# DLRM forward: embedding lookups, pairwise feature products and a top MLP

A Trainium2 kernel in raw Bass, and a series of changes to it. Each change is traced through the code, then its result is given.

Eleven small tables, in six groups, are looked up by matmuls of one-hot ids against the high and low parts of each table, accumulated in `gram_ps` through `hot_bank`; the other tables, and table 0 for the first 256 samples, are fetched by indirect DMA on the gpsimd queue and turned by the tensor engine through `turn_ps`. The scalar engine copies both kinds into `features_t` with `place_hot` and `place_pass`. For nine pieces of the batch, `products` writes feature products to alternating halves of `gram_ps`, the scalar and vector engines copy them into `pairs` by quadrant, and `fold` merges the two halves of `pairs`. Four tiles of 128 samples then go through layer 1, a relu, layer 2 and a weighted sum. All engines are ordered by counting semaphores such as `placed`, `hot_placed`, `gram_done`, `pairs_act`, `pairs_dve`, `folded` and `layer1_out`.

## The inputs

The reference program's inputs, by name, type and shape:

~~~text
r_dense_features: float32 [512, 128]
ids: int32 [512, 26]
tbl_0: float32 [1250, 128]
tbl_1: float32 [1000, 128]
tbl_2: float32 [1250, 128]
tbl_3: float32 [1250, 128]
tbl_4: float32 [12500, 128]
tbl_5: float32 [1250, 128]
tbl_6: float32 [125000, 128]
tbl_7: float32 [1000, 128]
tbl_8: float32 [12500, 128]
tbl_9: float32 [1250, 128]
tbl_10: float32 [1250, 128]
tbl_11: float32 [1250, 128]
tbl_12: float32 [12500, 128]
tbl_13: float32 [1000, 128]
tbl_14: float32 [12500, 128]
tbl_15: float32 [12500, 128]
tbl_16: float32 [1000, 128]
tbl_17: float32 [12500, 128]
tbl_18: float32 [1250, 128]
tbl_19: float32 [1000, 128]
tbl_20: float32 [1250, 128]
tbl_21: float32 [1000, 128]
tbl_22: float32 [12500, 128]
tbl_23: float32 [1000, 128]
tbl_24: float32 [1250, 128]
tbl_25: float32 [1000, 128]
W_top1: float32 [607, 512]
b_top1: float32 [512]
W_top2: float32 [512, 256]
b_top2: float32 [256]
W_top3: float32 [256, 1]
~~~

## The kernel

This version passes the check below.

~~~python
from contextlib import ExitStack
import numpy as np
import concourse.bass as bass
from concourse import mybir
F32 = mybir.dt.float32
F32R = mybir.dt.float32r
I32 = mybir.dt.int32
I16 = mybir.dt.int16
ALU = mybir.AluOpType
ACT = mybir.ActivationFunctionType
TABLES = 26
FEATURES = TABLES + 1
SLOTS = 32
COLUMNS = 14
PAIR_PARTS = 4
HOT_GROUPS = ((1, 7), (2, 3), (13, 16), (19, 21), (23, 25), (0,))
GROUP_PARTS = (8, 10, 8, 8, 8, 10)
LATE = 256
HOT = tuple(i for group in HOT_GROUPS for i in group)
HOT_PARTS = tuple(parts for group, parts in zip(HOT_GROUPS, GROUP_PARTS) for i in group)
GATHERED = tuple(i for i in range(TABLES) if i not in HOT)
PIECE_PARTS = 4
def group_cuts(g):
    if g == 0:
        return ((0, 2), (2, 2), (4, 4))
    return tuple((c, min(PIECE_PARTS, GROUP_PARTS[g] - c)) for c in range(0, GROUP_PARTS[g], PIECE_PARTS))
PIECES_HOT = [(g, t, c, count) for g in range(len(HOT_GROUPS)) for c, count in group_cuts(g) for t in range(len(HOT_GROUPS[g]))]
PARTS = [(g, c) for g in range(len(HOT_GROUPS)) for c in range(GROUP_PARTS[g])]
UNIT, BLOCK = 32, 64
TOGETHER = 4
UNITS_PER_TILE = 4
GROUPS = 3
SINGLE = len(GATHERED) - GROUPS * TOGETHER
PASSES = 1 + UNITS_PER_TILE
GATHERS = 1 + SINGLE + UNITS_PER_TILE * GROUPS
TURN_BEHIND = {(1, 1): 0, (1, 5): 1, (1, 9): 2, (2, 3): 3, (2, 7): 4, (3, 3): 5, (3, 7): 6, (4, 3): 7, (4, 7): 8, (5, 9): 9}
LOW_BEHIND = ((0, 0), (0, 0), (0, 1), (0, 2), (0, 3), (0, 4), (0, 7), (1, 0), (1, 2), (1, 3), (1, 4), (1, 6), (1, 7), (1, 8), (2, 0), (2, 2), (2, 5), (2, 7), (3, 0), (3, 2), (3, 5), (3, 7), (4, 0), (4, 2), (4, 5), (4, 7), (5, 3))
DIRECT = 6
WARM = (4, 3)
FEATURE_OF = (0, *(1 + i for i in HOT), *(1 + i for i in GATHERED))
def pair_places():
    for k in range(4):
        for g in range(SLOTS):
            for i in range(PAIR_PARTS):
                c = 4 * i + k
                if g >= FEATURES or c >= COLUMNS:
                    yield 32 * k + g, i, None, False
                elif c + 1 <= g <= c + 13:
                    yield 32 * k + g, i, (c, g), False
                elif c + COLUMNS < FEATURES and g != c + COLUMNS:
                    yield 32 * k + g, i, (min(g, c + COLUMNS), max(g, c + COLUMNS)), True
                else:
                    yield 32 * k + g, i, None, False
FREE_ROWS = ((27, 5, 0, 4), (59, 5, 0, 4), (91, 5, 0, 3), (64, 64, 3, 1), (123, 5, 0, 3))
def dense_places():
    return [(p, i) for row, rows, part, parts in FREE_ROWS for i in range(part, part + parts) for p in range(row, row + rows)]
def pieces():
    whole = [(n * BLOCK, BLOCK) for n in range(7)]
    return whole + [(7 * BLOCK, UNIT), (7 * BLOCK + UNIT, UNIT)]
PIECES = pieces()
def sample_order():
    return [first + (2 * h + a) * (size // 4) + q for first, size in PIECES for q in range(size // 4) for a in range(2) for h in range(2)]
def pieces_through(sample):
    return sum(first + count <= sample for first, count in PIECES)
def pass_of(u):
    return PASSES * (u // UNITS_PER_TILE) + 1 + u % UNITS_PER_TILE
def dlrm_program(nc, ids, gathered_tables, hot_ids, hot_tables, dense_t, dense_f, w_pairs, w_dense, w2, columns, last_rows, late_rows, y):
    dim, batch = dense_f.shape
    P = 128
    tiles, units, blocks = batch // P, batch // UNIT, batch // BLOCK
    tile_blocks, quads = P // BLOCK, BLOCK // 4
    hidden1, hidden2 = w_pairs.shape[2], w2.shape[1]
    n1, n2 = hidden1 // P, hidden2 // P
    n_hot, n_groups, n_pieces = len(HOT), len(HOT_GROUPS), len(PIECES_HOT)
    piece_ring, ids_ring, rows_ring, hot_ring = 8, 3, 9, 8
    passes = tiles * PASSES
    widest = max(GROUPS, SINGLE + 1)
    assert hidden1 == 512 and 1 + n_hot + len(GATHERED) == FEATURES
    with ExitStack() as ctx:
        def sbuf(name, shape, dt=F32):
            return ctx.enter_context(nc.sbuf_tensor(name, shape, dt))
        def psum(name, shape):
            return ctx.enter_context(nc.psum_tensor(name, shape, F32))
        def sem(name):
            return ctx.enter_context(nc.semaphore(name))
        ids_sb = sbuf("ids_sb", [P, tiles + 1, GATHERS], I32)
        row_at = sbuf("row_at", [P, tiles, GATHERS], I32)
        rows = sbuf("rows", [P, rows_ring, widest, dim])
        dense_sb = sbuf("dense_sb", [P, batch])
        features_t = sbuf("features_t", [P, batch // 2, SLOTS, 2])
        pairs = sbuf("pairs", [P, 2, 2, PAIR_PARTS, P])
        late_sb = sbuf("late_sb", [P, PAIR_PARTS], I32)
        w_pairs_sb = sbuf("w_pairs_sb", [P, PAIR_PARTS, hidden1])
        w_dense_sb = sbuf("w_dense_sb", [P, 2, hidden1])
        w2_sb = sbuf("w2_sb", [P, n1, hidden2])
        b1_sb = sbuf("b1_sb", [P, n1])
        last_rows_sb = sbuf("last_rows_sb", [P, 2, hidden2])
        hidden1_t = sbuf("hidden1_t", [P, n1, P])
        biased2 = sbuf("biased2", [P, hidden2])
        weighed2 = sbuf("weighed2", [P, 2, hidden2])
        ones = sbuf("ones", [1, P])
        y_columns = sbuf("y_columns", [P, tiles])
        y_rows = sbuf("y_rows", [tiles, P])
        ident = sbuf("ident", [P, P])
        row_ids = sbuf("row_ids", [P, 2, max(GROUP_PARTS)])
        hot_ids_sb = sbuf("hot_ids_sb", [P, ids_ring, 2, batch], I16)
        table_sb = sbuf("table_sb", [P, piece_ring, PIECE_PARTS * dim])
        table_hi = sbuf("table_hi", [P, piece_ring, PIECE_PARTS * dim], F32R)
        table_lo = sbuf("table_lo", [P, piece_ring, PIECE_PARTS * dim], F32R)
        one_hot = sbuf("one_hot", [P, hot_ring, 2, batch], F32R)
        turn_ps = psum("turn_ps", [P, 2, 512])
        gram_ps = psum("gram_ps", [P, 2, quads, 2 * SLOTS])
        layer1_ps = psum("layer1_ps", [P, 512])
        layer2_ps = psum("layer2_ps", [P, 512])
        first_ids_in, ids_in, dense_in, rows_found = sem("first_ids_in"), sem("ids_in"), sem("dense_in"), sem("rows_found")
        second_hot_ids_in = sem("second_hot_ids_in")
        hot_ids_in = [sem(f"hot_ids_in{g}") for g in range(n_groups)]
        piece_in = [sem(f"piece_in{q}") for q in range(n_pieces)]
        weights_in, pair_weights_in, dense_weights_in = sem("weights_in"), sem("pair_weights_in"), sem("dense_weights_in")
        w_summed, w_joined = sem("w_summed"), sem("w_joined")
        slots_zeroed, pairs_zeroed = sem("slots_zeroed"), sem("pairs_zeroed")
        ones_made = sem("ones_made")
        ident_zeroed, ident_made, row_ids_made = sem("ident_zeroed"), sem("ident_made"), sem("row_ids_made")
        hi_made, hi_banked, lo_made, one_hot_made = sem("hi_made"), sem("hi_banked"), sem("lo_made"), sem("one_hot_made")
        first_one_hot_made = sem("first_one_hot_made")
        part_used, hot_placed = sem("part_used"), sem("hot_placed")
        dense_joined = [sem(f"dense_joined{t}") for t in range(tiles)]
        rows_in = [sem(f"rows_in{p}") for p in range(passes)]
        last_rows_in = sem("last_rows_in")
        turned, placed = sem("turned"), sem("placed")
        dense_placed = sem("dense_placed")
        gram_done, pairs_act, pairs_dve, folded = sem("gram_done"), sem("pairs_act"), sem("pairs_dve"), sem("folded")
        layer1_done, layer1_out = sem("layer1_done"), sem("layer1_out")
        layer2_done, layer2_biased = sem("layer2_done"), sem("layer2_biased")
        y_out, y_turned, y_copied, y_stored = sem("y_out"), sem("y_turned"), sem("y_copied"), sem("y_stored")
        n_other_loads = 4
        n_w_runs = sum(d == 0 or dense_places()[d - 1] != (p - 1, i) for d, (p, i) in enumerate(dense_places()[:dim]))
        first_gathered = 1 + n_hot
        def samples_of(p):
            t, h = p // PASSES, p % PASSES - 1
            return (t * P, P) if h < 0 else (t * P + h * UNIT, UNIT)
        def early(p):
            return p // PASSES * P < LATE
        def gathers_of(p):
            return SINGLE + early(p) if p % PASSES == 0 else GROUPS
        def tables_of(p):
            return SINGLE + early(p) if p % PASSES == 0 else GROUPS * TOGETHER
        def pass_columns(p):
            first, size = samples_of(p)
            at = first_gathered - early(p) if size == P else first_gathered + SINGLE
            return features_t[:, first // 2:(first + size) // 2, at:at + tables_of(p), :]
        def turned_pass(p):
            first, size = samples_of(p)
            return turn_ps[:, p % 2, 0:tables_of(p) * size].rearrange("p (s b two) -> p b s two", two=2, b=size // 2)
        last_turned = turn_ps[:, passes % 2, 0:UNIT * TOGETHER]
        def pair_block(n, j, k):
            count = len(range(k, COLUMNS, 4))
            first, size = PIECES[n]
            nq = size // 4
            b = first % P + nq * j
            at = FEATURES * (j % 2)
            src = gram_ps[32 * j:32 * j + FEATURES, n % 2, 0:nq, at:at + 2 * COLUMNS].rearrange("p q (h c) -> p h c q", h=2)
            return pairs[32 * k:32 * k + FEATURES, first // P % 2, :, 0:count, b:b + nq], src[:, :, k:k + 4 * (count - 1) + 1:4, :]
        def quadrants_of_act(n):
            return (0, 1)
        def hot_bank(g, t):
            return gram_ps[:, g % 2, t * quads // 2:(t + 1) * quads // 2, :].rearrange("p q c -> p (q c)")
        hi_banks = [layer1_ps[:, :], layer2_ps[:, :]]
        def row_id(g, c):
            return row_ids[:, int(GROUP_PARTS[g] == max(GROUP_PARTS)), c:c + 1]
        def first_sample(g):
            return LATE if g == n_groups - 1 else 0
        def tables_through(g):
            return sum(len(group) for group in HOT_GROUPS[:g + 1])
        def hot_table(g, t):
            return tables_through(g) - len(HOT_GROUPS[g]) + t
        def parts_through(g, c):
            return PARTS.index((g, c)) + 1
        def piece_uses(q):
            g, t, first, count = PIECES_HOT[q]
            return parts_through(g, first + count - 1)
        def pieces_of(g):
            return [q for q, piece in enumerate(PIECES_HOT) if piece[0] == g]
        def piece_columns(of, q, c=None):
            g, t, first, count = PIECES_HOT[q]
            span = slice(0, count * dim) if c is None else slice((c - first) * dim, (c - first + 1) * dim)
            return of[:, q % piece_ring, span]
        def piece_with(g, t, c):
            return [q for q, (pg, pt, first, count) in enumerate(PIECES_HOT) if (pg, pt) == (g, t) and first <= c < first + count][0]
        def one_hot_at(g, c):
            return one_hot[:, PARTS.index((g, c)) % hot_ring, :, :]
        layer1_at = [layer1_ps[:, m * P:(m + 1) * P] for m in range(n1)]
        layer2_at = [layer2_ps[:, h * hidden2:(h + 1) * hidden2] for h in range(2)]
        spare = gram_ps[:, 1, quads // 2:quads // 2 + 2, :].rearrange("p q c -> p (q c)")
        last_layer1_at = [layer1_ps[:, 0:P], turn_ps[:, 0, 0:P], turn_ps[:, 1, 0:P], spare]
        y_rows_at = layer1_ps[0:tiles, P:2 * P]
        def piece_in_memory(q):
            g, t, first, count = PIECES_HOT[q]
            at = (sum(HOT_PARTS[:hot_table(g, t)]) + first) * dim
            return hot_tables[:, at:at + count * dim]
        with nc.Block() as block:
            @block.sync
            def _(sp):
                def load_hot_ids(g):
                    first, size = hot_table(g, 0), len(HOT_GROUPS[g])
                    if g >= ids_ring:
                        sp.wait_ge(one_hot_made, parts_through(g - ids_ring, GROUP_PARTS[g - ids_ring] - 1))
                    sp.dma_start(hot_ids_sb[:, g % ids_ring, 0:size, first_sample(g):], hot_ids[:, first:first + size, first_sample(g):]).then_inc(hot_ids_in[g], 16)
                def load_piece(q):
                    if q >= piece_ring:
                        sp.wait_ge(lo_made, q - piece_ring + 1)
                    sp.dma_start(piece_columns(table_sb, q), piece_in_memory(q)).then_inc(piece_in[q], 16)
                sp.dma_start(ids_sb[:, 0:2, :], ids[:, 0:2, :]).then_inc(first_ids_in, 16)
                for q in pieces_of(0):
                    load_piece(q)
                for g in range(1, n_groups):
                    load_hot_ids(g)
                    for q in pieces_of(g):
                        load_piece(q)
                    if g == 1:
                        sp.dma_start(ids_sb[:, 2:, :], ids[:, 2:, :]).then_inc(ids_in, 16)
                    if g == 3:
                        sp.dma_start(w_dense_sb[:, :, :], w_dense).then_inc(dense_weights_in, 16)
                        sp.dma_start(dense_sb[:, :], dense_f).then_inc(dense_in, 16)
                        sp.dma_start(w_pairs_sb[:, :, :], w_pairs).then_inc(pair_weights_in, 16)
                sp.dma_start(w2_sb[:, :, :], w2.rearrange("(c p) n -> p c n", p=P)).then_inc(weights_in, 16)
                sp.dma_start(last_rows_sb[:, :, :], last_rows.broadcast_to([P, 2, hidden2])).then_inc(weights_in, 16)
                sp.dma_start(b1_sb[:, :], columns).then_inc(weights_in, 16)
                sp.dma_start(late_sb[:, :], late_rows).then_inc(weights_in, 16)
                def join_dense(t):
                    at = 0
                    for row, rows_, part, parts in FREE_ROWS:
                        sp.dma_start(pairs[row:row + rows_, t % 2, 0, part:part + parts, :],
                                     dense_t[at:at + rows_ * parts, t * P:(t + 1) * P].rearrange("(i r) b -> r i b", i=parts)
                                     ).then_inc(dense_joined[t], 16)
                        at += rows_ * parts
                sp.wait_ge(w_summed, 1)
                sp.wait_ge(pair_weights_in, 16)
                for d, (p, i) in enumerate(dense_places()[:dim]):
                    if d == 0 or dense_places()[d - 1] != (p - 1, i):
                        run = 1
                        while d + run < dim and dense_places()[d + run] == (p + run, i):
                            run += 1
                        sp.dma_start(w_pairs_sb[p:p + run, i, :], w_dense_sb[d:d + run, 0, :]).then_inc(w_joined, 16)
                sp.wait_ge(pairs_zeroed, 2)
                join_dense(0)
                join_dense(1)
                for t in range(tiles - 2):
                    sp.wait_ge(layer1_done, (t + 1) * n1)
                    join_dense(t + 2)
                sp.wait_ge(y_copied, 1)
                sp.dma_start(y.rearrange("(t p) o -> t (p o)", p=P), y_rows[:, :]).then_inc(y_stored, 16)
                sp.wait_ge(y_stored, 16)
            @block.gpsimd
            def _(pool):
                nc.gpsimd.memset(ident[:, :], 0.0).then_inc(ident_zeroed, 1)
                for kind, parts in enumerate((min(GROUP_PARTS), max(GROUP_PARTS))):
                    nc.gpsimd.iota(row_ids[:, kind, 0:parts], pattern=[[1, parts]], base=0, channel_multiplier=parts,
                                   allow_small_or_imprecise_dtypes=True).then_inc(row_ids_made, 1)
                pool.wait_ge(ident_zeroed, 1)
                nc.gpsimd.affine_select(out=ident[:, :], in_=ident[:, :], compare_op=ALU.not_equal, fill=1.0,
                                        base=0, pattern=[[-1, P]], channel_multiplier=1).then_inc(ident_made, 1)
                nc.gpsimd.memset(features_t[:, batch // 4:, FEATURES:SLOTS, :], 0.0).then_inc(slots_zeroed, 1)
                nc.gpsimd.memset(pairs[:, 1, 1, :, :], 0.0).then_inc(pairs_zeroed, 1)
                for t in range(tiles):
                    if t > 0:
                        pool.wait_ge(rows_found, 2)
                    for h in range(PASSES):
                        p = PASSES * t + h
                        if p >= rows_ring:
                            pool.wait_ge(turned, p - rows_ring + 1)
                        for m in range(gathers_of(p)):
                            at = m + (not early(p)) if h == 0 else 1 + SINGLE + (h - 1) * GROUPS + m
                            if (p, m) == (0, 0):
                                pool.wait_ge(first_ids_in, 16)
                                found = ids_sb[:, 1, 0:1]
                            else:
                                if (p, m) == (0, 1):
                                    pool.wait_ge(rows_found, 1)
                                found = row_at[:, t, at:at + 1]
                            pool.indirect_dma_start(rows[:, p % rows_ring, m, :], None, gathered_tables,
                                                    bass.IndirectOffsetOnAxis(ap=found, axis=0)
                                                    ).then_inc(last_rows_in if t == tiles - 1 and at == GATHERS - 1
                                                               else rows_in[p], 16)
            @block.scalar
            def _(act):
                act.dma_start(hot_ids_sb[:, 0, 0:1, :], hot_ids[:, 0:1, :]).then_inc(hot_ids_in[0], 16)
                act.dma_start(hot_ids_sb[:, 0, 1:2, :], hot_ids[:, 1:2, :]).then_inc(second_hot_ids_in, 16)
                def place_pass(p):
                    act.wait_ge(turned, p + 1)
                    act.copy(pass_columns(p), turned_pass(p)).then_inc(placed, 1)
                def place_last_pass():
                    p, most = passes - 1, TOGETHER * (GROUPS - 1)
                    act.wait_ge(turned, p + 1)
                    act.copy(pass_columns(p)[:, :, 0:most, :], turned_pass(p)[:, :, 0:most, :]).then_inc(placed, 1)
                    act.wait_ge(turned, p + 2)
                    act.copy(pass_columns(p)[:, :, most:, :], last_turned.rearrange("p (s b two) -> p b s two", two=2, s=TOGETHER)).then_inc(placed, 1)
                def split(these):
                    for q in these:
                        act.wait_ge(piece_in[q], 16)
                        if q >= piece_ring:
                            act.wait_ge(part_used, piece_uses(q - piece_ring))
                        nc.scalar.activation(piece_columns(table_hi, q), piece_columns(table_sb, q), ACT.Copy).then_inc(hi_made, 1)
                    for q in these:
                        if q < DIRECT:
                            continue
                        if q >= DIRECT + 2:
                            act.wait_ge(lo_made, q - 1)
                        act.wait_ge(hi_made, q + 1)
                        nc.scalar.activation(hi_banks[q % 2][:, 0:PIECES_HOT[q][3] * dim], piece_columns(table_hi, q).bitcast(F32),
                                             ACT.Copy).then_inc(hi_banked, 1)
                def place_hot(g):
                    act.wait_ge(part_used, parts_through(g, GROUP_PARTS[g] - 1))
                    first = first_sample(g)
                    for t in range(len(HOT_GROUPS[g])):
                        act.copy(features_t[:, first // 2:batch // 2, 1 + hot_table(g, t), :],
                                 hot_bank(g, t)[:, first:batch].rearrange("p (b two) -> p b two", two=2)).then_inc(hot_placed, 1)
                turn_in = {place: p for place, p in TURN_BEHIND.items()}
                for q in pieces_of(0):
                    split([q])
                split(pieces_of(1)[0:1])
                split(pieces_of(1)[1:2])
                split(pieces_of(1)[2:4])
                place_hot(0)
                place_pass(turn_in[1, 1])
                split(pieces_of(1)[4:])
                split(pieces_of(2)[:2])
                place_pass(turn_in[1, 5])
                split(pieces_of(2)[2:])
                place_pass(turn_in[1, 9])
                split(pieces_of(3)[:2])
                place_hot(1)
                split(pieces_of(3)[2:])
                place_pass(turn_in[2, 3])
                split(pieces_of(4)[:2])
                place_pass(turn_in[2, 7])
                place_hot(2)
                split(pieces_of(4)[2:])
                place_pass(turn_in[3, 3])
                split(pieces_of(5)[:2])
                place_pass(turn_in[3, 7])
                place_hot(3)
                split(pieces_of(5)[2:])
                place_pass(turn_in[4, 3])
                place_pass(turn_in[4, 7])
                place_hot(4)
                place_hot(5)
                place_pass(turn_in[5, 9])
                def pairs_of_act(n, quadrants=(0, 1)):
                    act.wait_ge(gram_done, n + 1)
                    for j in quadrants:
                        for k in range(4):
                            last = act.copy(*pair_block(n, j, k))
                    if j == quadrants_of_act(n)[-1]:
                        last.then_inc(pairs_act, 1)
                def layer1_relu(t, at):
                    if t >= 1:
                        act.wait_ge(layer2_done, t)
                    for m in range(n1):
                        if t < tiles - 1:
                            act.wait_ge(layer1_done, (t + 1) * n1)
                        else:
                            act.wait_ge(layer1_done, t * n1 + m + 1)
                        nc.scalar.activation(hidden1_t[:, m, :], at[m], ACT.Relu, bias=b1_sb[:, m:m + 1]).then_inc(layer1_out, 1)
                act.wait_ge(weights_in, 16 * n_other_loads)
                act.wait_ge(pairs_zeroed, 2)
                pairs_of_act(0)
                pairs_of_act(1)
                place_pass(PASSES * 2)
                pairs_of_act(2)
                place_pass(pass_of(8))
                place_pass(pass_of(9))
                pairs_of_act(3)
                layer1_relu(0, layer1_at)
                pairs_of_act(4, (0,))
                place_pass(pass_of(10))
                place_pass(pass_of(11))
                pairs_of_act(4, (1,))
                pairs_of_act(5)
                layer1_relu(1, layer1_at)
                place_pass(PASSES * 3)
                place_pass(pass_of(12))
                place_pass(pass_of(13))
                layer1_relu(2, layer1_at)
                place_pass(pass_of(14))
                pairs_of_act(6)
                pairs_of_act(7, (0,))
                place_last_pass()
                pairs_of_act(7, (1,))
                pairs_of_act(8)
                layer1_relu(tiles - 1, last_layer1_at)
                act.wait_ge(y_turned, 1)
                act.copy(y_rows[:, :], y_rows_at).then_inc(y_copied, 1)
            @block.vector
            def _(dve):
                nc.vector.memset(features_t[:, 0:batch // 4, FEATURES:SLOTS, :], 0.0).then_inc(slots_zeroed, 1)
                nc.vector.memset(ones[:, :], 1.0).then_inc(ones_made, 1)
                nc.vector.memset(pairs[:, 0, 1, :, :], 0.0).then_inc(pairs_zeroed, 1)
                dve.wait_ge(first_ids_in, 16)
                nc.vector.tensor_tensor(row_at[:, 0, :], ids_sb[:, 1, :], ids_sb[:, 0, :], ALU.add).then_inc(rows_found, 1)
                dve.wait_ge(row_ids_made, 2)
                def find_other_rows():
                    dve.wait_ge(ids_in, 16)
                    starts = ids_sb[:, 0:1, :].broadcast_to([P, tiles - 1, GATHERS])
                    nc.vector.tensor_tensor(row_at[:, 1:, :], ids_sb[:, 2:, :], starts, ALU.add).then_inc(rows_found, 1)
                def low_part(q):
                    if q < DIRECT:
                        dve.wait_ge(hi_made, q + 1)
                        high = piece_columns(table_hi, q).bitcast(F32)
                    else:
                        dve.wait_ge(hi_banked, q + 1 - DIRECT)
                        high = hi_banks[q % 2][:, 0:PIECES_HOT[q][3] * dim]
                    if q >= piece_ring:
                        dve.wait_ge(part_used, piece_uses(q - piece_ring))
                    nc.vector.tensor_tensor(piece_columns(table_lo, q), piece_columns(table_sb, q), high, ALU.subtract).then_inc(lo_made, 1)
                def one_hot_part(g, c):
                    size = len(HOT_GROUPS[g])
                    if c == 0:
                        dve.wait_ge(hot_ids_in[g], 16)
                    if parts_through(g, c) > hot_ring:
                        dve.wait_ge(part_used, parts_through(g, c) - hot_ring)
                    some = slice(first_sample(g), batch)
                    if (g, c) == (0, 0):
                        nc.vector.tensor_scalar(one_hot_at(g, c)[:, 0, :], hot_ids_sb[:, 0, 0, :], row_id(g, c), None, ALU.is_equal).then_inc(first_one_hot_made, 1)
                        dve.wait_ge(second_hot_ids_in, 16)
                        nc.vector.tensor_scalar(one_hot_at(g, c)[:, 1, :], hot_ids_sb[:, 0, 1, :], row_id(g, c), None, ALU.is_equal).then_inc(one_hot_made, 1)
                    else:
                        nc.vector.tensor_scalar(one_hot_at(g, c)[:, 0:size, some], hot_ids_sb[:, g % ids_ring, 0:size, some], row_id(g, c),
                                                None, ALU.is_equal).then_inc(one_hot_made, 1)
                def sum_dense_weights():
                    dve.wait_ge(dense_weights_in, 16)
                    nc.vector.tensor_tensor(w_dense_sb[:, 0, :], w_dense_sb[:, 0, :], w_dense_sb[:, 1, :], ALU.add).then_inc(w_summed, 1)
                for g in range(n_groups):
                    for c in range(GROUP_PARTS[g]):
                        one_hot_part(g, c)
                        for q, place in enumerate(LOW_BEHIND):
                            if place == (g, c):
                                low_part(q)
                        if (g, c) == (1, 8):
                            find_other_rows()
                        if (g, c) == (4, 1):
                            sum_dense_weights()
                dve.wait_ge(dense_in, 16)
                nc.vector.tensor_copy(features_t[:, :, 0, :], dense_sb[:, :].rearrange("p (b two) -> p b two", two=2)).then_inc(dense_placed, 1)
                def pairs_of_dve(n):
                    dve.wait_ge(gram_done, n + 1)
                    for j in [j for j in range(4) if j not in quadrants_of_act(n)]:
                        for k in range(4):
                            last = nc.vector.tensor_copy(*pair_block(n, j, k))
                    last.then_inc(pairs_dve, 1)
                def fold(n):
                    dve.wait_ge(pairs_act, n + 1)
                    dve.wait_ge(pairs_dve, n + 1)
                    first, size = PIECES[n]
                    dve.wait_ge(dense_joined[first // P], 16 * len(FREE_ROWS))
                    b = first % P
                    both = pairs[:, first // P % 2, :, :, b:b + size]
                    late = late_sb[:, :].rearrange("p (i o) -> p i o", o=1).broadcast_to([P, PAIR_PARTS, size])
                    nc.vector.copy_predicated(both[:, 0], late, both[:, 1]).then_inc(folded, 1)
                def score(t):
                    dve.wait_ge(layer2_done, t + 1)
                    biased = layer2_at[t % 2]
                    if t < tiles - 1:
                        nc.vector.tensor_tensor(biased2[:, :], layer2_at[t % 2], last_rows_sb[:, 0, :], ALU.add).then_inc(layer2_biased, 1)
                        dve.wait_ge(layer2_biased, t + 1)
                        biased = biased2[:, :]
                    nc.vector.scalar_tensor_tensor(weighed2[:, t % 2, :], biased, 0.0, last_rows_sb[:, 1, :], ALU.max, ALU.mult,
                                                   accum_out=y_columns[:, t:t + 1]).then_inc(y_out, 1)
                dve.wait_ge(weights_in, 16 * n_other_loads)
                dve.wait_ge(pairs_zeroed, 2)
                pairs_of_dve(0)
                pairs_of_dve(1)
                fold(0)
                fold(1)
                pairs_of_dve(2)
                fold(2)
                pairs_of_dve(3)
                fold(3)
                pairs_of_dve(4)
                fold(4)
                score(0)
                pairs_of_dve(5)
                fold(5)
                score(1)
                pairs_of_dve(6)
                fold(6)
                pairs_of_dve(7)
                fold(7)
                pairs_of_dve(8)
                fold(8)
                score(2)
                score(3)
            @block.tensor
            def _(pe):
                def turn_pass(p):
                    if p >= 2:
                        pe.wait_ge(placed, p - 1)
                    pe.wait_ge(rows_in[p], 16 * gathers_of(p))
                    for m in range(gathers_of(p)):
                        last = nc.tensor.transpose(turn_ps[:, p % 2, m * P:(m + 1) * P], rows[:, p % rows_ring, m, :], ident[:, :])
                    last.then_inc(turned, 1)
                def turn_last_pass():
                    p = passes - 1
                    pe.wait_ge(placed, p - 1)
                    pe.wait_ge(rows_in[p], 16 * (GROUPS - 1))
                    for m in range(GROUPS - 1):
                        last = nc.tensor.transpose(turn_ps[:, p % 2, m * P:(m + 1) * P], rows[:, p % rows_ring, m, :], ident[:, :])
                    last.then_inc(turned, 1)
                    pe.wait_ge(placed, p)
                    pe.wait_ge(last_rows_in, 16)
                    nc.tensor.transpose(last_turned, rows[:, p % rows_ring, GROUPS - 1, :], ident[:, :]).then_inc(turned, 1)
                def products(n):
                    first, size = PIECES[n]
                    if n < 2:
                        pe.wait_ge(slots_zeroed, 2)
                        pe.wait_ge(dense_placed, 1)
                        pe.wait_ge(hot_placed, n_hot - 1 + n)
                    pe.wait_ge(placed, pass_of((first + size) // UNIT - 1) + 1 + (first + size == batch))
                    if n >= 2:
                        pe.wait_ge(pairs_act, n - 1)
                        pe.wait_ge(pairs_dve, n - 1)
                    for q in range(size // 4):
                        for h in range(2):
                            two = first // 2 + 2 * q
                            last = nc.tensor.matmul(gram_ps[64 * h:64 * h + SLOTS + FEATURES, n % 2, q, 0:2 * FEATURES],
                                                    features_t[:, two:two + 2, :, h].rearrange("p a s -> p (a s)")[:, 0:SLOTS + FEATURES],
                                                    features_t[:, two:two + 2, 0:FEATURES, h], start=True, stop=True)
                    last.then_inc(gram_done, 1)
                def layer1_pairs(t, m, at):
                    pe.wait_ge(folded, pieces_through((t + 1) * P))
                    for i in range(PAIR_PARTS):
                        last = nc.tensor.matmul(at[m], w_pairs_sb[:, i, m * P:(m + 1) * P], pairs[:, t % 2, 0, i, :],
                                                start=(i == 0), stop=(i == PAIR_PARTS - 1))
                    last.then_inc(layer1_done, 1)
                def layer1(t, parts):
                    if t >= 1:
                        pe.wait_ge(layer1_out, t * n1)
                    for m in parts:
                        layer1_pairs(t, m, layer1_at)
                def layer2(t):
                    if t >= 1:
                        pe.wait_ge(layer2_biased, t)
                    for i in range(n1):
                        if t == tiles - 1:
                            pe.wait_ge(layer1_out, t * n1 + i + 1)
                        elif i == 0:
                            pe.wait_ge(layer1_out, (t + 1) * n1)
                        last = nc.tensor.matmul(layer2_at[t % 2], hidden1_t[:, i, :], w2_sb[:, i, :],
                                                start=(i == 0 and t < tiles - 1), stop=(i == n1 - 1))
                    last.then_inc(layer2_done, 1)
                def last_bias():
                    pe.wait_ge(layer2_biased, tiles - 1)
                    pe.wait_ge(weights_in, 16 * n_other_loads)
                    pe.wait_ge(ones_made, 1)
                    nc.tensor.matmul(layer2_at[(tiles - 1) % 2], ones[:, :], last_rows_sb[0:1, 0, :], start=True, stop=False)
                pe.wait_ge(ident_made, 1)
                for copies in WARM:
                    idents = ident[:, :].rearrange("p (o c) -> p o c", o=1).broadcast_to([P, copies, P])
                    nc.tensor.matmul(turn_ps[:, 1, 0:copies * P], ident[:, :], idents, start=True, stop=True)
                for g, c in PARTS:
                    if c == 0 and g >= 2:
                        pe.wait_ge(hot_placed, tables_through(g - 2))
                    for t in range(len(HOT_GROUPS[g])):
                        if (g, c, t) == (0, 0, 0):
                            pe.wait_ge(first_one_hot_made, 1)
                        elif t == 0 or (g, c) == (0, 0):
                            pe.wait_ge(one_hot_made, parts_through(g, c))
                        q = piece_with(g, t, c)
                        if c == PIECES_HOT[q][2]:
                            pe.wait_ge(hi_made, q + 1)
                            pe.wait_ge(lo_made, q + 1)
                        nc.tensor.matmul(hot_bank(g, t)[:, first_sample(g):], piece_columns(table_hi, q, c), one_hot_at(g, c)[:, t, first_sample(g):],
                                         start=(c == 0), stop=False)
                        last = nc.tensor.matmul(hot_bank(g, t)[:, first_sample(g):], piece_columns(table_lo, q, c), one_hot_at(g, c)[:, t, first_sample(g):],
                                                start=False, stop=(c == GROUP_PARTS[g] - 1))
                    last.then_inc(part_used, 1)
                    if (g, c) in TURN_BEHIND:
                        turn_pass(TURN_BEHIND[g, c])
                products(0)
                products(1)
                turn_pass(PASSES * 2)
                products(2)
                turn_pass(pass_of(8))
                products(3)
                turn_pass(pass_of(9))
                pe.wait_ge(w_joined, 16 * n_w_runs)
                layer1(0, (0, 1, 2, 3))
                products(4)
                turn_pass(pass_of(10))
                turn_pass(pass_of(11))
                layer2(0)
                products(5)
                layer1(1, (0, 1, 2, 3))
                turn_pass(PASSES * 3)
                turn_pass(pass_of(12))
                layer2(1)
                layer1(2, (0, 1))
                turn_pass(pass_of(13))
                layer1(2, (2, 3))
                products(6)
                turn_pass(pass_of(14))
                products(7)
                layer2(2)
                turn_last_pass()
                products(8)
                for m in range(n1):
                    layer1_pairs(tiles - 1, m, last_layer1_at)
                last_bias()
                layer2(tiles - 1)
                pe.wait_ge(y_out, tiles)
                nc.tensor.transpose(y_rows_at, y_columns[:, :], ident[:, :]).then_inc(y_turned, 1)
def kernel(**inputs):
    import numpy as _np
    import concourse.bacc as _bacc
    from concourse import mybir as _mybir
    from concourse.bass_utils import run_bass_kernel_spmd as _run
    nc = _bacc.Bacc("TRN2", target_bir_lowering=False, num_devices=1)
    arrays = {}
    def give(name, a):
        a = _np.ascontiguousarray(a)
        arrays[f"in_{name}"] = a
        return nc.dram_tensor(f"in_{name}", a.shape, _mybir.dt.from_np(a.dtype), kind="ExternalInput").ap()
    w1 = _np.asarray(inputs["W_top1"])
    dim = inputs["r_dense_features"].shape[1]
    pair_row = {}
    for a in range(FEATURES):
        for b in range(a + 1, FEATURES):
            pair_row[a, b] = dim + len(pair_row)
    w_pairs = _np.zeros((128, PAIR_PARTS, w1.shape[1]), w1.dtype)
    late_rows = _np.zeros((128, PAIR_PARTS), _np.int32)
    for p, i, pair, late in pair_places():
        late_rows[p, i] = late
        if pair is not None:
            w_pairs[p, i] = w1[pair_row[tuple(sorted(FEATURE_OF[s] for s in pair))]]
    w_dense = _np.stack([w1[:dim], w1[dim + len(pair_row):]], axis=1)
    dense = _np.asarray(inputs["r_dense_features"])
    dense_t = _np.zeros((len(dense_places()), dense.shape[0]), dense.dtype)
    dense_t[:dim] = dense.T
    order = sample_order()
    columns = _np.asarray(inputs["b_top1"]).reshape(-1, 128).T
    last_rows = _np.stack([_np.asarray(inputs[n]).reshape(-1) for n in ("b_top2", "W_top3")])[None]
    tables = [_np.asarray(inputs[f"tbl_{i}"]) for i in range(TABLES)]
    ids = _np.asarray(inputs["ids"])[order]
    looked_up_late = HOT[-1:]
    singles = looked_up_late + GATHERED[:SINGLE]
    single = ids[:, list(singles)].reshape(-1, 128, 1 + SINGLE).transpose(1, 0, 2)
    by_unit = ids[:, list(GATHERED[SINGLE:])].reshape(-1, UNITS_PER_TILE, UNIT, GROUPS, TOGETHER)
    by_unit = by_unit.transpose(4, 2, 0, 1, 3).reshape(128, -1, UNITS_PER_TILE * GROUPS)
    in_memory = looked_up_late + GATHERED
    starts = _np.cumsum([0] + [tables[i].shape[0] for i in in_memory])[:-1].astype(_np.int32)
    single_starts = _np.tile(starts[None, :1 + SINGLE], (128, 1))
    unit_starts = _np.tile(_np.repeat(starts[1 + SINGLE:].reshape(GROUPS, TOGETHER).T, UNIT, axis=0), UNITS_PER_TILE)
    table_starts = _np.concatenate([single_starts, unit_starts], axis=1).astype(_np.int32)
    low_halves = _np.ascontiguousarray(ids.T[list(HOT)]).view(_np.int16)[:, ::2]
    hot_tables = []
    for i, parts in zip(HOT, HOT_PARTS):
        padded = _np.zeros((128 * parts, dim), w1.dtype)
        padded[:tables[i].shape[0]] = tables[i]
        hot_tables.append(padded.reshape(128, parts * dim))
    args = [
        give("ids", _np.concatenate([table_starts[:, None], _np.concatenate([single, by_unit], axis=2)], axis=1)),
        give("gathered_tables", _np.concatenate([tables[i] for i in in_memory])),
        give("hot_ids", _np.broadcast_to(low_halves, (128, *low_halves.shape))),
        give("hot_tables", _np.concatenate(hot_tables, axis=1)),
        give("dense_t", dense_t),
        give("dense_f", dense[order].T),
        give("w_pairs", w_pairs),
        give("w_dense", w_dense),
        give("w2", inputs["W_top2"]),
        give("columns", columns),
        give("last_rows", last_rows),
        give("late_rows", late_rows),
    ]
    y = nc.dram_tensor("y", (inputs["ids"].shape[0], 1), _mybir.dt.float32, kind="ExternalOutput").ap()
    dlrm_program(nc, *args, y)
    r = _run(nc, [arrays], core_ids=[0])
    return r.results[0]["y"]
~~~

## The check

Each version is built for the chip and then run in the instruction-level simulator with its race detector on. The run must end, and the outputs must be finite and agree with the reference within bounds. A version can fail by a data race (a PSUM bank conflict among them), a semaphore race, a deadlock, NaN or inf, wrong values, a read of memory that it has not written, or a refusal by the build. The simulator fills memory that was never written with NaN and refuses most reads of bytes that still belong to an earlier tile.

## Change 1, to the kernel above

~~~diff
--- before.py
+++ after.py
@@ -34,8 +34,8 @@
 PASSES = 1 + UNITS_PER_TILE
 GATHERS = 1 + SINGLE + UNITS_PER_TILE * GROUPS
 TURN_BEHIND = {(1, 1): 0, (1, 5): 1, (1, 9): 2, (2, 3): 3, (2, 7): 4, (3, 3): 5, (3, 7): 6, (4, 3): 7, (4, 7): 8, (5, 9): 9}
-LOW_BEHIND = ((0, 0), (0, 0), (0, 1), (0, 2), (0, 3), (0, 4), (0, 7), (1, 0), (1, 2), (1, 3), (1, 4), (1, 6), (1, 7), (1, 8), (2, 0), (2, 2), (2, 5), (2, 7), (3, 0), (3, 2), (3, 5), (3, 7), (4, 0), (4, 2), (4, 5), (4, 7), (5, 3))
-DIRECT = 6
+LOW_BEHIND = ((0, 1), (0, 1), (0, 2), (0, 2), (0, 4), (0, 4), (0, 7), (1, 0), (1, 2), (1, 3), (1, 4), (1, 6), (1, 7), (1, 8), (2, 0), (2, 2), (2, 5), (2, 7), (3, 0), (3, 2), (3, 5), (3, 7), (4, 0), (4, 2), (4, 5), (4, 7), (5, 3))
+DIRECT = 4
 WARM = (4, 3)
 FEATURE_OF = (0, *(1 + i for i in HOT), *(1 + i for i in GATHERED))
 def pair_places():
@@ -159,10 +159,10 @@
             nq = size // 4
             b = first % P + nq * j
             at = FEATURES * (j % 2)
-            src = gram_ps[32 * j:32 * j + FEATURES, n % 2, 0:nq, at:at + 2 * COLUMNS].rearrange("p q (h c) -> p h c q", h=2)
+            src = gram_ps[32 * j:32 * j + FEATURES, (n + 1) % 2, 0:nq, at:at + 2 * COLUMNS].rearrange("p q (h c) -> p h c q", h=2)
             return pairs[32 * k:32 * k + FEATURES, first // P % 2, :, 0:count, b:b + nq], src[:, :, k:k + 4 * (count - 1) + 1:4, :]
         def quadrants_of_act(n):
-            return (0, 1)
+            return (0,) if n == 7 else (0, 1)
         def hot_bank(g, t):
             return gram_ps[:, g % 2, t * quads // 2:(t + 1) * quads // 2, :].rearrange("p q c -> p (q c)")
         hi_banks = [layer1_ps[:, :], layer2_ps[:, :]]
@@ -191,7 +191,7 @@
             return one_hot[:, PARTS.index((g, c)) % hot_ring, :, :]
         layer1_at = [layer1_ps[:, m * P:(m + 1) * P] for m in range(n1)]
         layer2_at = [layer2_ps[:, h * hidden2:(h + 1) * hidden2] for h in range(2)]
-        spare = gram_ps[:, 1, quads // 2:quads // 2 + 2, :].rearrange("p q c -> p (q c)")
+        spare = gram_ps[:, 0, quads // 2:quads // 2 + 2, :].rearrange("p q c -> p (q c)")
         last_layer1_at = [layer1_ps[:, 0:P], turn_ps[:, 0, 0:P], turn_ps[:, 1, 0:P], spare]
         y_rows_at = layer1_ps[0:tiles, P:2 * P]
         def piece_in_memory(q):
@@ -372,21 +372,20 @@
                 place_pass(pass_of(9))
                 pairs_of_act(3)
                 layer1_relu(0, layer1_at)
-                pairs_of_act(4, (0,))
+                pairs_of_act(4)
                 place_pass(pass_of(10))
                 place_pass(pass_of(11))
-                pairs_of_act(4, (1,))
-                pairs_of_act(5)
                 layer1_relu(1, layer1_at)
                 place_pass(PASSES * 3)
+                pairs_of_act(5)
                 place_pass(pass_of(12))
                 place_pass(pass_of(13))
+                pairs_of_act(6, (0,))
+                place_pass(pass_of(14))
+                pairs_of_act(6, (1,))
+                place_last_pass()
                 layer1_relu(2, layer1_at)
-                place_pass(pass_of(14))
-                pairs_of_act(6)
                 pairs_of_act(7, (0,))
-                place_last_pass()
-                pairs_of_act(7, (1,))
                 pairs_of_act(8)
                 layer1_relu(tiles - 1, last_layer1_at)
                 act.wait_ge(y_turned, 1)
@@ -522,7 +521,7 @@
                     for q in range(size // 4):
                         for h in range(2):
                             two = first // 2 + 2 * q
-                            last = nc.tensor.matmul(gram_ps[64 * h:64 * h + SLOTS + FEATURES, n % 2, q, 0:2 * FEATURES],
+                            last = nc.tensor.matmul(gram_ps[64 * h:64 * h + SLOTS + FEATURES, (n + 1) % 2, q, 0:2 * FEATURES],
                                                     features_t[:, two:two + 2, :, h].rearrange("p a s -> p (a s)")[:, 0:SLOTS + FEATURES],
                                                     features_t[:, two:two + 2, 0:FEATURES, h], start=True, stop=True)
                     last.then_inc(gram_done, 1)
@@ -587,22 +586,23 @@
                 layer1(0, (0, 1, 2, 3))
                 products(4)
                 turn_pass(pass_of(10))
+                layer2(0)
                 turn_pass(pass_of(11))
-                layer2(0)
-                products(5)
                 layer1(1, (0, 1, 2, 3))
                 turn_pass(PASSES * 3)
+                products(5)
+                layer2(1)
                 turn_pass(pass_of(12))
-                layer2(1)
                 layer1(2, (0, 1))
                 turn_pass(pass_of(13))
-                layer1(2, (2, 3))
+                layer1(2, (2,))
                 products(6)
+                layer1(2, (3,))
                 turn_pass(pass_of(14))
                 products(7)
-                layer2(2)
                 turn_last_pass()
                 products(8)
+                layer2(2)
                 for m in range(n1):
                     layer1_pairs(tiles - 1, m, last_layer1_at)
                 last_bias()
~~~

The change swaps the gram_ps bank used by products, pair_block and spare, lowers DIRECT to 4 with new LOW_BEHIND places, and reorders later scalar and tensor work. Two things are to be checked: whether products(0) and products(1) write their gram_ps banks only after place_hot has read them, and whether every wait in the reordered streams can be met.

`place_hot(5)` reads `hot_bank(5, 0)`, which lies in `gram_ps[:, 1]` because `g % 2` is 1. With `first_sample(5)` equal to 256 it reads columns 256 to 511, the room of quads 4 to 7, and it waits only for `part_used` 52. `products(0)` now writes index `(n + 1) % 2`, also 1, at quads 0 to 15. Its `pe.wait_ge(hot_placed, n_hot - 1 + n)` asks for 10, and `place_hot(0)` to `place_hot(4)` supply those, two tables each. The eleventh increment belongs to `place_hot(5)`; `products(1)` waits for it, but writes `gram_ps[:, 0]`.

So after part 52 the matmul at quad 4 can write the bank while the scalar engine reads it. By the Trainium skill's page "PSUM — Partial Sum Buffer" this pair in one bank and quadrant is a collision, and table 0's sums can be overwritten before they are read.

The reordered waits can be met: `products(5)` needs `placed` 15 and `products(8)` needs 21, each from passes turned ahead of it. The streams run on, and the unordered write and read decide.

Verdict: it fails with a data race.

Result: the version failed with a data race.

~~~text
PsumBankConflict: PSUM bank conflict (core 0): Activation READ(gram_ps) and the earlier PE WRITE(gram_ps) both use PSUM bank 4, partitions 0-31, and nothing orders them: the earlier instruction is PE instruction #231 and engine Activation is only synchronized with PE instructions through #219. Two engines may not access one 2048-byte PSUM bank within the same 32-partition quadrant at the same time, reads included and whether or not their bytes overlap (here partitions 0-58 on PE and 0-127 on Activation): the bank is one single-ported RAM per partition and the hardware does not arbitrate. On trn2 the NEFF runs to completion and NRT reports TRAINIUM_NC_ERROR_TYPE_PSUM_COLLISION (NRT_EXEC_COMPLETED_WITH_ERR, code 1004), a colliding read can return corrupted data and a colliding Activation or DVE write is mostly dropped; measured for every pairing of a PE write, an Activation read or write and a DVE read or write in one block, clean across quadrants and across banks. Order the two with a semaphore wait, or put them on different banks. (neuron-cc's scheduler fences such pairs, in a pass concourse does not run; Tile serializes the accesses to each PSUM bank.)
[cut]
~~~

## Change 2, to the kernel above

~~~diff
--- before.py
+++ after.py
@@ -34,8 +34,8 @@
 PASSES = 1 + UNITS_PER_TILE
 GATHERS = 1 + SINGLE + UNITS_PER_TILE * GROUPS
 TURN_BEHIND = {(1, 1): 0, (1, 5): 1, (1, 9): 2, (2, 3): 3, (2, 7): 4, (3, 3): 5, (3, 7): 6, (4, 3): 7, (4, 7): 8, (5, 9): 9}
-LOW_BEHIND = ((0, 0), (0, 0), (0, 1), (0, 2), (0, 3), (0, 4), (0, 7), (1, 0), (1, 2), (1, 3), (1, 4), (1, 6), (1, 7), (1, 8), (2, 0), (2, 2), (2, 5), (2, 7), (3, 0), (3, 2), (3, 5), (3, 7), (4, 0), (4, 2), (4, 5), (4, 7), (5, 3))
-DIRECT = 6
+LOW_BEHIND = ((0, 1), (0, 1), (0, 2), (0, 2), (0, 4), (0, 4), (0, 7), (1, 0), (1, 2), (1, 3), (1, 4), (1, 6), (1, 7), (1, 8), (2, 0), (2, 2), (2, 5), (2, 7), (3, 0), (3, 2), (3, 5), (3, 7), (4, 0), (4, 2), (4, 5), (4, 7), (5, 3))
+DIRECT = 4
 WARM = (4, 3)
 FEATURE_OF = (0, *(1 + i for i in HOT), *(1 + i for i in GATHERED))
 def pair_places():
@@ -162,7 +162,7 @@
             src = gram_ps[32 * j:32 * j + FEATURES, n % 2, 0:nq, at:at + 2 * COLUMNS].rearrange("p q (h c) -> p h c q", h=2)
             return pairs[32 * k:32 * k + FEATURES, first // P % 2, :, 0:count, b:b + nq], src[:, :, k:k + 4 * (count - 1) + 1:4, :]
         def quadrants_of_act(n):
-            return (0, 1)
+            return (0,) if n == 7 else (0, 1)
         def hot_bank(g, t):
             return gram_ps[:, g % 2, t * quads // 2:(t + 1) * quads // 2, :].rearrange("p q c -> p (q c)")
         hi_banks = [layer1_ps[:, :], layer2_ps[:, :]]
@@ -372,21 +372,20 @@
                 place_pass(pass_of(9))
                 pairs_of_act(3)
                 layer1_relu(0, layer1_at)
-                pairs_of_act(4, (0,))
+                pairs_of_act(4)
                 place_pass(pass_of(10))
                 place_pass(pass_of(11))
-                pairs_of_act(4, (1,))
-                pairs_of_act(5)
                 layer1_relu(1, layer1_at)
                 place_pass(PASSES * 3)
+                pairs_of_act(5)
                 place_pass(pass_of(12))
                 place_pass(pass_of(13))
+                pairs_of_act(6, (0,))
+                place_pass(pass_of(14))
+                pairs_of_act(6, (1,))
+                place_last_pass()
                 layer1_relu(2, layer1_at)
-                place_pass(pass_of(14))
-                pairs_of_act(6)
                 pairs_of_act(7, (0,))
-                place_last_pass()
-                pairs_of_act(7, (1,))
                 pairs_of_act(8)
                 layer1_relu(tiles - 1, last_layer1_at)
                 act.wait_ge(y_turned, 1)
@@ -587,22 +586,23 @@
                 layer1(0, (0, 1, 2, 3))
                 products(4)
                 turn_pass(pass_of(10))
+                layer2(0)
                 turn_pass(pass_of(11))
-                layer2(0)
-                products(5)
                 layer1(1, (0, 1, 2, 3))
                 turn_pass(PASSES * 3)
+                products(5)
+                layer2(1)
                 turn_pass(pass_of(12))
-                layer2(1)
                 layer1(2, (0, 1))
                 turn_pass(pass_of(13))
-                layer1(2, (2, 3))
+                layer1(2, (2,))
                 products(6)
+                layer1(2, (3,))
                 turn_pass(pass_of(14))
                 products(7)
-                layer2(2)
                 turn_last_pass()
                 products(8)
+                layer2(2)
                 for m in range(n1):
                     layer1_pairs(tiles - 1, m, last_layer1_at)
                 last_bias()
~~~

The change lowers DIRECT to 4, moves early LOW_BEHIND places, gives one quadrant of piece 7 to the vector engine, and reorders later scalar and tensor work. Two things are to be checked: whether every wait in the reordered streams can be met, and whether each hi_banks half is rewritten only after low_part has read it.

The hot loop ends with `placed` 10. `turn_pass(pass_of(11))` needs 13, given before `layer1_relu(0, layer1_at)`, whose `layer1_out` 4 releases `layer2(0)`. `products(5)` needs 15, from passes 13 and 14. `layer1_relu(1, layer1_at)` needs `layer2_done` 1 and `layer1_done` 8, both issued ahead of `products(5)`. `products(6)` needs 18 and `products(7)` 19; pass 18 is placed after `pairs_of_act(6, (0,))`, which needs `gram_done` 7. `products(8)` needs `placed` 21 and `pairs_act` 7, both supplied before `layer1_relu(2, layer1_at)`. That relu needs `layer1_done` 12 and `layer2_done` 2, ahead of `products(8)`, and frees `layer2(2)`. For piece 7 quadrant 0 is the last of `quadrants_of_act`, so `pairs_act` reaches 9 and `folded` 9.

From `q` = 4 on, pieces alternate over `hi_banks[q % 2]`. From `q` = 6 the scalar engine waits `lo_made` >= `q - 1`. The places in `LOW_BEHIND` never decrease, so on the strict-FIFO vector queue that count means `low_part(q - 2)` has read the same half. Pieces 4 and 5 are read behind `(0, 4)`, needing `hi_banked` 1 and 2. The moved low parts all stand ahead of part 9, the first whose `one_hot_part` waits for `part_used`, so the tensor engine's waits for them can be met.

Verdict: it passes the check.

Result: the version passed the check.

## Change 3, on top of change 2

~~~diff
--- before.py
+++ after.py
@@ -205,7 +205,7 @@
                     first, size = hot_table(g, 0), len(HOT_GROUPS[g])
                     if g >= ids_ring:
                         sp.wait_ge(one_hot_made, parts_through(g - ids_ring, GROUP_PARTS[g - ids_ring] - 1))
-                    sp.dma_start(hot_ids_sb[:, g % ids_ring, 0:size, first_sample(g):], hot_ids[:, first:first + size, first_sample(g):]).then_inc(hot_ids_in[g], 16)
+                    sp.dma_start(hot_ids_sb[:, g % ids_ring, 0:size, :], hot_ids[:, first:first + size, :]).then_inc(hot_ids_in[g], 16)
                 def load_piece(q):
                     if q >= piece_ring:
                         sp.wait_ge(lo_made, q - piece_ring + 1)
@@ -242,7 +242,7 @@
                         while d + run < dim and dense_places()[d + run] == (p + run, i):
                             run += 1
                         sp.dma_start(w_pairs_sb[p:p + run, i, :], w_dense_sb[d:d + run, 0, :]).then_inc(w_joined, 16)
-                sp.wait_ge(pairs_zeroed, 2)
+                sp.wait_ge(pairs_zeroed, 1)
                 join_dense(0)
                 join_dense(1)
                 for t in range(tiles - 2):
@@ -254,17 +254,16 @@
             @block.gpsimd
             def _(pool):
                 nc.gpsimd.memset(ident[:, :], 0.0).then_inc(ident_zeroed, 1)
-                for kind, parts in enumerate((min(GROUP_PARTS), max(GROUP_PARTS))):
+                for kind, parts in enumerate((GROUP_PARTS[-1], max(GROUP_PARTS))):
                     nc.gpsimd.iota(row_ids[:, kind, 0:parts], pattern=[[1, parts]], base=0, channel_multiplier=parts,
                                    allow_small_or_imprecise_dtypes=True).then_inc(row_ids_made, 1)
                 pool.wait_ge(ident_zeroed, 1)
                 nc.gpsimd.affine_select(out=ident[:, :], in_=ident[:, :], compare_op=ALU.not_equal, fill=1.0,
                                         base=0, pattern=[[-1, P]], channel_multiplier=1).then_inc(ident_made, 1)
                 nc.gpsimd.memset(features_t[:, batch // 4:, FEATURES:SLOTS, :], 0.0).then_inc(slots_zeroed, 1)
-                nc.gpsimd.memset(pairs[:, 1, 1, :, :], 0.0).then_inc(pairs_zeroed, 1)
+                nc.gpsimd.memset(pairs[:, :, 1, :, :], 0.0).then_inc(pairs_zeroed, 1)
                 for t in range(tiles):
-                    if t > 0:
-                        pool.wait_ge(rows_found, 2)
+                    pool.wait_ge(rows_found, 1 + min(t, 1))
                     for h in range(PASSES):
                         p = PASSES * t + h
                         if p >= rows_ring:
~~~

The change loads hot_ids over the whole batch, takes the first row_ids kind from GROUP_PARTS[-1], widens the gpsimd memset of pairs, and alters waits on pairs_zeroed and rows_found. Two things are to be checked: whether writes to pairs by different engines are ordered wherever they overlap, and whether row_id(g, c) matches the hot_tables layout for every group.

The vector stream opens with three memsets, the third being `nc.vector.memset(pairs[:, 0, 1, :, :], 0.0)`. The gpsimd stream now runs `nc.gpsimd.memset(pairs[:, :, 1, :, :], 0.0)`, whose second index covers 0 and 1, so all of the vector engine's bytes are written by both. The wait ahead of it on gpsimd is on `ident_zeroed`, gpsimd's own semaphore; the first on a vector semaphore, `rows_found`, stands after the memset. The two writes are unordered, a data race on `pairs`. Both store 0.0, and the copies into that half wait for `pairs_zeroed` 2, so on a chip this pair alone would leave zeros; the race detector refuses it.

`row_id` picks kind 0 for the 8-part groups 0, 2, 3 and 4. Kind 0 is now built with `GROUP_PARTS[-1]`, which is 10, giving 10p + c, while `padded.reshape(128, parts * dim)` puts row 8p + c there. At partition 1, part 0, id 10 selects row 8. These lookups are wrong, a second fault. It would show only in the outputs; the memsets stand at the head of their streams and are met first.

Verdict: it fails with a data race.

Result: the version failed with a data race.

~~~text
RaceCondition: Single-core race (core 0)
WRITE(pairs) without proper synchronization with prior op WRITE(pairs) which is DVE instruction #3, but this WRITE is only synchronized with DVE instructions through #0.
Prior Instruction I-695 : DVE Memset out=[dt.float32@pairs_set+512:[[2048, 128], [1, 512]]] mode=Const constant=0  update:S[pairs_zeroed]++1
Current Instruction I-167 :  PL Memset out=[dt.float32@pairs_set+512:[[2048, 128], [1024, 2], [1, 512]]] mode=Const constant=0  update:S[pairs_zeroed]++1
~~~

## Change 4, on top of change 2

~~~diff
--- before.py
+++ after.py
@@ -191,7 +191,7 @@
             return one_hot[:, PARTS.index((g, c)) % hot_ring, :, :]
         layer1_at = [layer1_ps[:, m * P:(m + 1) * P] for m in range(n1)]
         layer2_at = [layer2_ps[:, h * hidden2:(h + 1) * hidden2] for h in range(2)]
-        spare = gram_ps[:, 1, quads // 2:quads // 2 + 2, :].rearrange("p q c -> p (q c)")
+        spare = gram_ps[:, 0, quads // 2:quads // 2 + 2, :].rearrange("p q c -> p (q c)")
         last_layer1_at = [layer1_ps[:, 0:P], turn_ps[:, 0, 0:P], turn_ps[:, 1, 0:P], spare]
         y_rows_at = layer1_ps[0:tiles, P:2 * P]
         def piece_in_memory(q):
~~~

The change moves spare, the PSUM region for the last quarter of the final layer-1 output, from gram_ps half 1 to half 0. Two things are to be checked: whether all reads of products(8) from half 0 finish before layer1_pairs writes spare, and whether spare holds only that quarter's sums until layer1_relu reads it.

Each half of `gram_ps` holds 16 quads of 64 fp32, 1024 values or two 2 KiB banks. `spare` takes quads 8 and 9 of half 0, the first 128 columns of its second bank. Piece 8 has size 32, so `products(8)` writes quads 0 to 7, the first bank, and `pair_block` reads `0:nq` with `nq` 8. `layer1_pairs` waits for `folded` 9, and `fold(8)` waits for `pairs_act` 9 and `pairs_dve` 9, so these reads have ended. The second bank was last filled by `products(6)`, with quads 8 to 15; its copies give `pairs_act` 7 and `pairs_dve` 7, for which `products(8)` waits.

The group for `m` = 3 has four matmuls, the first with `start=(i == 0)`. By the Trainium skill's page "PSUM — Partial Sum Buffer" it clears the written-bits of that one bank, so it overwrites piece 6's values and the other three add. `layer1_done` was 15 and is 16 after this group; `layer1_relu` waits for `t * n1 + m + 1`, also 16. The later tensor writes go to `layer2_at` and `y_rows_at`, in `layer2_ps` and `layer1_ps`, so `spare` stays intact.

Verdict: it passes the check.

Result: the version passed the check.
